# A change to a kernel

A Trainium2 kernel in raw Bass. Each change is traced through the code before it is run; then its result is given, and at the end why.

## The inputs

The reference program's inputs, by name, type and shape:

~~~text
x: float32 [4, 48, 48, 128]
L0_conv_in_proj_w: float32 [512, 128]
L0_conv_conv_w: float32 [256, 1, 3, 3]
L0_conv_conv_b: float32 [256]
L0_conv_x_proj_w: float32 [4, 40, 256]
L0_conv_dt_proj_w: float32 [4, 256, 8]
L0_conv_dt_proj_b: float32 [4, 256]
L0_conv_A_logs: float32 [1024, 16]
L0_conv_Ds: float32 [1024]
L0_conv_norm_g: float32 [256]
L0_conv_norm_b: float32 [256]
L0_conv_out_proj_w: float32 [128, 256]
L0_ffn_sigma: float32 [16]
L0_ffn_phi: float32 [4096, 16]
L0_ffn_M_u: float32 [4, 3, 128, 128]
L0_ffn_M_phi_plus: float32 [4, 16, 128, 128]
L0_ffn_M_phi_minus: float32 [4, 16, 128, 128]
L0_ffn_log_weights: float32 [4]
L0_ffn_gumbel: float32 [4]
L1_conv_fw0: float32 [128, 128, 32, 2]
L1_conv_fw1: float32 [128, 128, 32, 2]
L1_conv_w1: float32 [128, 512]
L1_conv_b1: float32 [512]
L1_conv_w2: float32 [512, 128]
L1_conv_b2: float32 [128]
L1_ffn_gate_w: float32 [64, 128]
L1_ffn_gate_b: float32 [64]
L1_ffn_weight1: float32 [64, 129, 512]
L1_ffn_weight2: float32 [64, 513, 128]
L2_conv_w_qkv: float32 [128, 384]
L2_conv_w_out: float32 [128, 128]
L2_conv_b_out: float32 [128]
L2_ffn_gate_w: float32 [64, 128]
L2_ffn_gate_b: float32 [64]
L2_ffn_weight1: float32 [64, 129, 512]
L2_ffn_weight2: float32 [64, 513, 128]
L3_conv_alpha_in: float32 [1]
L3_conv_beta_in: float32 [1]
L3_conv_W_la: float32 [128, 128]
L3_conv_b_la: float32 [128]
L3_conv_W_ga: float32 [128, 128]
L3_conv_b_ga: float32 [128]
L3_conv_W_lb: float32 [128, 128]
L3_conv_b_lb: float32 [128]
L3_conv_W_gb: float32 [128, 128]
L3_conv_b_gb: float32 [128]
L3_conv_alpha_o: float32 [1]
L3_conv_beta_o: float32 [1]
L3_conv_W_go: float32 [128, 128]
L3_conv_b_go: float32 [128]
L3_conv_W_lo: float32 [128, 128]
L3_conv_b_lo: float32 [128]
L3_ffn_router_w: float32 [128, 8]
L3_ffn_router_b: float32 [8]
L3_ffn_expert_w: float32 [8, 128, 128]
L3_ffn_expert_b: float32 [8, 128]
~~~

## The kernel

This version passes the check below. Parts that the changes do not touch are left out, as marked.

~~~python
from contextlib import ExitStack
import numpy as np
import concourse.bass as bass
from concourse import mybir
P = 128
B, H, W, C = 4, 48, 48, 128
S = H * W
T = B * S
G = T // 256
GB = G // B
HALF = S // 2
F32 = mybir.dt.float32
# ... lines 13 to 25 left out
        self.start, self.per, self.outer = self.base + self.n, per, (self.base, self.n)
# ... lines 27 to 49 left out
def layer_norm(nc, name, X, XN, eps):
    NT = 2 * G
    BY_DVE, STEP = 36, 12
# ... lines 53 to 102 left out
def norm_and_turn(nc, name, X, XN, eps, ident=None, out_of=None, stores=()):
# ... lines 104 to 106 left out
    with ExitStack() as ctx:
        def sb(n, shape):
            return ctx.enter_context(nc.sbuf_tensor(f"{name}_{n}", shape, F32))
# ... lines 110 to 112 left out
        ps = ctx.enter_context(nc.psum_tensor(name + "_ps", [P, 8, 512], F32)) if out_of is not None else None
# ... lines 114 to 124 left out
        with nc.Block() as block:
# ... lines 126 to 136 left out
            def _(dve):
                ch = Chain(dve, s["own"])
                ch.link(dve.memset(epst[:, :], eps))
                def stats(part):
                    at = slice(part * TP, (part + 1) * TP)
# ... lines 142 to 152 left out
                def scale(part):
                    at = slice(part * TP, (part + 1) * TP)
# ... lines 155 to 171 left out
            def _(act):
# ... lines 173 to 176 left out
                def root(part):
                    at = slice(part * TP, (part + 1) * TP)
# ... lines 179 to 208 left out
        ps = ctx.enter_context(nc.psum_tensor(name + "_ps", [P, 2, 512], F32))
# ... lines 210 to 252 left out
    rows = ctx.enter_context(nc.sbuf_tensor(name + "_bias", [P, total], F32R))
    ones = ctx.enter_context(nc.sbuf_tensor(name + "_ones", [P, P], F32R))
    with nc.sbuf_tensor(name + "_raw", [33, 2, total], F32) as raw, nc.sbuf_tensor(name + "_plain", [P, total], F32) as plain:
        at = [sum(widths[:i]) for i in range(len(widths))]
# ... lines 257 to 281 left out
WIN = 768
# ... lines 283 to 287 left out
def window(ap, section):
# ... lines 289 to 291 left out
    return ap.rearrange("p (h w) -> p w h", w=W)[:, n * 16:(n + 1) * 16, :]
# ... lines 293 to 298 left out
        def sb(name, shape, dt=F32):
            return ctx.enter_context(nc.sbuf_tensor("ss_" + name, shape, dt))
# ... lines 301 to 329 left out
        ps = ctx.enter_context(nc.psum_tensor("ss_ps", [P, 8, 512], F32))
# ... lines 331 to 383 left out
def project_and_convolve(nc, s, scan, b, v):
    ps, xc, y, win, wtap, XT, XTpad, xpad, rowsb, convw, convb, xpw, dsum, dtr, sz = (v[n] for n in "ps xc y win wtap XT XTpad xpad rowsb convw convb xpw dsum dtr sz".split())
    dtw, dt, dtu, ringb, ringc, rows = (v[n] for n in "dtw dt dtu ringb ringc rows".split())
# ... lines 387 to 391 left out
    def at(c):
        return slice(c * R, (c + 1) * R)
    def inside(bank):
        return ps[:, bank, 0:R].rearrange("p (h w) -> p h w", w=W)
    with nc.Block() as block:
# ... lines 397 to 409 left out
        def _(pool):
# ... lines 411 to 415 left out
            pool.tensor_copy(XTpad[:, 1:49, 1:49], XT[:, :].rearrange("p (h w) -> p h w", w=W)).then_inc(s["framed"], 1)
        @block.tensor
        def _(pe):
# ... lines 419 to 435 left out
            for c in range(ON_PE):
                if c >= 2:
                    pe.wait_ge(s["gated"], c - 1)
                for t in range(9):
                    i, j = t // 3, t % 3
                    ins = pe.matmul(ps[:, 6 + c % 2, 0:R], wtap[:, t, :], XTpad[:, 8 * c + i:8 * c + i + 8, j:j + W], start=t == 0, stop=t == 8)
# ... lines 442 to 512 left out
        def _(dve):
            ch = Chain(dve, s["conv_own"])
            for d, first in ((0, 0), (1, 8 * ON_PE)):
                dve.wait_ge(s["padded"], NCH if d == 0 else NCH + len(LATE))
                out = y[:, d, :].rearrange("p (h w) -> p h w", w=W)[:, first:H, :]
                for t in range(9):
                    i, j = t // 3, t % 3
                    tap = xpad[:, d, first + i:H + i, j:j + W]
# ... lines 521 to 530 left out
            across = rowsb[64:128, :].rearrange("p (w h) -> p h w", h=H)
            ranks = dtr[64:96, :].rearrange("p (w h) -> p h w", h=H)
            for c in range(NCH):
                dve.wait_ge(s["made"], c + 1)
                dve.tensor_copy(across[:, 8 * c:8 * c + 8, :], ps[64:128, 2 * (c % 3), 0:R].rearrange("p (h w) -> p h w", w=W)).then_inc(s["odd_kept"], 1)
                dve.wait_ge(s["even_kept"], c + 1)
                dve.tensor_copy(ranks[:, 8 * c:8 * c + 8, :], dtr[0:32, at(c)].rearrange("p (h w) -> p h w", w=W))
# ... lines 538 to 543 left out
def scan_windows(nc, s, pre, b, v):
    ps, xc, y, dtw, a_neg, zero, ident = (v[n] for n in "ps xc y dtw a_neg zero ident".split())
    drive, hid, weighed, ringb, ringc, dt, dtu, dtr, last, rows = (v[n] for n in "drive hid weighed ringb ringc dt dtu dtr last rows".split())
# ... lines 547 to 554 left out
    SIDE = 256
    side = flat[:, 1536 + WIN:1536 + WIN + SIDE]
# ... lines 557 to 580 left out
    with nc.Block() as block:
        @block.sync
        def _(sp):
            def load(ring, t, half, sem):
                k, n = SECTIONS[t // NST]
                row = 64 * (k % 2) + 32 * half + NST * (k // 2) + t % NST
# ... lines 587 to 613 left out
        def _(pe):
            def step_input(i, d, at):
                k, n = SECTIONS[i]
                weights = dtw[:, k, d * P:(d + 1) * P]
                return pe.matmul(side, weights, dtr[:, n * WIN + at:n * WIN + at + SIDE], start=True, stop=True)
            def step_sum(i, d, at):
                pe.wait_ge(s["soft"], D2 * i + d + 1)
                pe.matmul(side, ident[:, :], dt[:, i % 2, d, at:at + SIDE], start=True, stop=False, skip_group_check=True)
                return pe.matmul(side, ident[:, :], dtu[:, i % 2, d, at:at + SIDE], start=False, stop=True, skip_group_check=True)
# ... lines 623 to 627 left out
            def add_weighed(t, d, a, e):
                n = t % NST
                return pe.matmul(acc[:, d * WIN + a:d * WIN + e], ident[:, :], weighed[:, t % DEEP, d, a:e], start=n == 0 and e - a == 512, stop=n == NST - 1, skip_group_check=True)
            for t in range(STATES):
                i, n = t // NST, t % NST
                beside(t + 2)
                if 0 <= n - FIRST_Y < 3 * D2:
                    d, part = (n - FIRST_Y) // 3, (slice(0, 1), slice(1, 3), slice(3, 4))[(n - FIRST_Y) % 3]
                    for a, e, rhs in list(pieces(y[:, d, :], SECTIONS[i], d))[part]:
                        pe.matmul(acc[:, a:e], ident[:, :], rhs, start=False, stop=False, skip_group_check=True)
                pe.wait_ge(s["weighted"], t + 1)
                pe.wait_ge(s["pool_weighted"], t + 1)
                if n == 0:
# ... lines 641 to 645 left out
                    pe.matmul(ps[:, 1, :], zero[:, :], bc(zero[:, None, :], [P, 4, P]), start=True, stop=False, skip_group_check=True)
# ... lines 647 to 652 left out
        def _(act):
            def keep_step(t):
                i, stage, d, at, count = job(t)
                act.wait_ge(s["z_full"], count)
                if stage:
                    act.activation(dt[:, i % 2, d, at:at + SIDE], side, ACT.Copy).then_inc(s["z_kept"], 1)
                else:
                    act.activation(dt[:, i % 2, d, at:at + SIDE], side, ACT.Relu)
                    act.activation(dtu[:, i % 2, d, at:at + SIDE], side, ACT.Abs).then_inc(s["z_kept"], 1)
# ... lines 662 to 784 left out
def norm_gate_project(nc, s, b, v):
    ps, y, xb, over, eps, ng, nb, wout, x_out = (v[n] for n in "ps y xb over eps ng nb wout x_out".split())
# ... lines 787 to 789 left out
    def at(c):
        return slice(c * R, (c + 1) * R)
# ... lines 792 to 877 left out
ROWS_T = S // RES
# ... lines 879 to 886 left out
PART_SLOTS = tuple(TRIO * n for n in PART_TRIOS)
# ... lines 888 to 895 left out
HALF_E = C // 2
# ... lines 897 to 902 left out
        def part(name, shape, dt=F32):
# ... lines 904 to 910 left out
        ps = held.enter_context(nc.psum_tensor("fq_ps", [P, 8, 512], F32))
# ... lines 912 to 920 left out
def taps_to_bins(nc, w, x_dram, ps, U, turned, fe, fa, sign, far, far_r, mats, lags, wgt, root, taps_dram):
# ... lines 922 to 926 left out
    at = SLOTS_F * STACK + RES * NK
# ... lines 928 to 930 left out
    with ExitStack() as ctx:
        def sb(name, shape):
            return ctx.enter_context(nc.sbuf_tensor("bw_" + name, shape, F32))
# ... lines 934 to 940 left out
        with nc.Block() as block:
# ... lines 942 to 967 left out
            def _(pe):
                pe.wait_ge(s["blank"], 2)
                pe.wait_ge(s["phi_loaded"], 32)
                for kg in range(GROUPS_K):
                    for k in range(4):
                        for q in range(2):
                            ins = pe.matmul(bank(kg)[AT_IM * q:AT_IM * q + RES, k * SLOTS_F:(k + 1) * SLOTS_F], by_lag[:, :, 4 * kg + k], fa[0:ROWS_T, q, :],
                                            start=True, stop=True, skip_group_check=True)
# ... lines 976 to 978 left out
                for n in range(TRIOS):
                    if n >= 8:
                        pe.wait_ge(s["lowered"], n - 7)
                    for j in range(TRIO):
                        slot = TRIO * n + j
                        ins = pe.matmul(bank(GROUPS_K + n)[0:STACK, j * 2 * RES:(j + 1) * 2 * RES], taps[:, slot, :], fe[:, slot, :],
                                        start=True, stop=True, skip_group_check=True)
# ... lines 986 to 1013 left out
            def _(dve):
                ch = Chain(dve, s["own"])
                for rows in (slice(32, 64), slice(96, 128)):
# ... lines 1017 to 1049 left out
def to_bins(nc, w, ps, U, turned, fe, fa, mats, lags, wgt, bins_dram, mats_dram):
# ... lines 1051 to 1071 left out
    with ExitStack() as ctx:
# ... lines 1073 to 1089 left out
        with nc.Block() as block:
            @block.tensor
            def _(pe):
# ... lines 1093 to 1096 left out
                def turn(ph, cg):
                    pair, first, slots = ph // 2, PART_SLOTS[0] * (ph % 2), PART_SLOTS[ph % 2]
                    for r in range(2):
                        bank_free(turned_at(ph, cg, r))
                    for c in range(8):
                        for r in range(2):
                            rows = slice(ROWS_T * r, ROWS_T * (r + 1))
                            for q in range(2):
                                ins = pe.matmul(bank(turned_at(ph, cg, r))[AT_IM * q:AT_IM * q + RES, c * slots:(c + 1) * slots],
                                                flat[rows, RES * pair:RES * (pair + 1), 8 * cg + c], fa[rows, q, first:first + slots],
                                                start=True, stop=True, skip_group_check=True)
                            if c == 7:
                                ins.then_inc(s["made"], 1)
                def bin_slots(ph, i):
                    n = binned_at(ph, i)
                    bank_free(n)
                    for j in range(TRIO):
                        for r in range(2):
                            at = (2 * j + r) * 2 * RES
                            ins = pe.matmul(bank(n)[:, at:at + 2 * RES], ax[:, TRIO * i + j, r, :], fe[:, PART_SLOTS[0] * (ph % 2) + TRIO * i + j, :],
                                            start=True, stop=True, skip_group_check=True)
# ... lines 1118 to 1173 left out
            def _(sp):
                def store_mats(n):
                    if n:
                        sp.wait_ge(s["cut_low"], PIECES * n)
                    for i, (wide, thin) in enumerate(((mats[2], lags[2]), (mats[2], lags[2]), (mats[3], lags[3]))):
                        rows, few = slice(TAPS * i, TAPS * (i + 1)), slice(STACK + LAGS * i, STACK + LAGS * (i + 1))
# ... lines 1180 to 1203 left out
STRETCH = (4, 3, 3, 4, 3, 3, 4, 3)
PARTS_Y = tuple(a + b for a, b in zip(STRETCH[0::2], STRETCH[1::2]))
def mix_bins(nc, w, bins_dram, taps_dram, mats_dram, prod_dram, back_dram):
# ... lines 1207 to 1212 left out
    def quads_of(stretch):
        first = sum(STRETCH[:stretch])
        return range(first, first + STRETCH[stretch])
# ... lines 1216 to 1219 left out
    with ExitStack() as ctx:
        def sb(name, shape, dt=F32):
            return ctx.enter_context(nc.sbuf_tensor("mb_" + name, shape, dt))
# ... lines 1223 to 1227 left out
        ps = ctx.enter_context(nc.psum_tensor("mb_ps", [P, 8, 512], F32))
        s = Signals(nc, "mb", "blank taps_loaded bins_loaded arranged " + " ".join(f"chunk{n}" for n in range(2 * CHUNKS_H)) + " made by_act by_dve multiplied prod_act prod_dve stored0 stored1 stored2 stored3 turned_loaded inverted back_act back_dve back_stored")
        stored = [s[f"stored{y}"] for y in range(4)]
        chunk_loaded = [s[f"chunk{n}"] for n in range(2 * CHUNKS_H)]
        def load_mats(eng, n, chunk):
            part = slice(chunk * PIECE, (chunk + 1) * PIECE)
# ... lines 1234 to 1243 left out
        def keep_fills(eng, copy, sem, c, h, stretch, odd):
            for n in (4 * stretch + odd, 4 * stretch + 2 + odd):
                eng.wait_ge(s["made"], filled(c, h, n) + 1)
                if n == odd and c:
                    eng.wait_ge(s["multiplied"], 4 * (2 * c + h - 1))
                copy(*fill_part(h, n)).then_inc(sem, 1)
        def keep_products(eng, copy, sem, block_, y):
            eng.wait_ge(s["multiplied"], 4 * block_ + y + 1)
# ... lines 1252 to 1259 left out
        with nc.Block() as block:
            @block.tensor
            def _(pe):
                def fill(c, h, n):
# ... lines 1264 to 1266 left out
                    for e in range(2):
                        first = (h * HALF_E + 2 * n + e) * P
                        ins = pe.matmul(ps[:, n % 4, e * COLS:(e + 1) * COLS], mats[:, first:first + P], taps[:, c % 2, :], start=True, stop=True, skip_group_check=True)
                    ins.then_inc(s["made"], 1)
                def multiply(c, h, stretch):
# ... lines 1272 to 1279 left out
                    for q in quads_of(stretch):
                        at = (q - part_of(y)[0]) * HALF_E
                        for m in range(2):
                            for g in range(4):
                                n = 4 * q + g
                                ins = pe.matmul(ps[32 * g:32 * g + 8, 4 + y % 2, at:at + HALF_E], bins[:, c % 2, n, 1 - m:3 - m, :].rearrange("p m b -> p (m b)"),
                                                mix[:, h, 2 * n + m, :], start=m == 0, stop=m == 1, skip_group_check=True)
                    if stretch % 2:
                        ins.then_inc(s["multiplied"], 1)
                def invert(c, j):
# ... lines 1290 to 1293 left out
                    pe.matmul(ps[0:TALL, 6 + j % 2, :], fi[:, j, :], prod_t[:, j, :], start=True, stop=True, skip_group_check=True).then_inc(s["inverted"], 1)
# ... lines 1295 to 1315 left out
            def _(pool):
                for c in range(TRIOS):
                    pool.wait_ge(s["bins_loaded"], 16 * (c + 1))
                    if c >= 2:
                        pool.wait_ge(s["multiplied"], 4 * (2 * c - 2))
                    def into(m):
# ... lines 1322 to 1324 left out
                    pool.tensor_copy(into(1), source(0))
                    pool.tensor_copy(into(2), source(1))
                    pool.tensor_scalar(into(0), source(1), -1.0, None, ALU.mult).then_inc(s["arranged"], 1)
# ... lines 1328 to 1423 left out
def from_bins(nc, w, back_dram, x_dram, out_dram):
    HALF_R = RES // 2
    STEP, RING_Z = 3, 3
    STEPS = HALF_R // STEP
    with ExitStack() as ctx:
        def sb(name, shape):
            return ctx.enter_context(nc.sbuf_tensor("fb_" + name, shape, F32))
        ff, X = sb("ff", [PART_ROWS[0], 2, 32]), sb("x", [P, HALF_R, B, C])
        Z = sb("z", [PART_ROWS[0], RING_Z, 2, 2, STEP, B * C])
        ps = ctx.enter_context(nc.psum_tensor("fb_ps", [P, 8, 512], F32))
# ... lines 1434 to 1438 left out
        with nc.Block() as block:
            @block.sync
            def _(sp):
                def load(n):
                    if n >= RING_Z:
                        sp.wait_ge(s["made"], STEP * (n - RING_Z + 1))
                    for half in range(2):
                        for u in range(2):
                            first = HALF_R * u + STEP * n
                            rows = back_dram[first:first + STEP, PART_ROWS[0] * half:PART_ROWS[0] * half + PART_ROWS[half], :].rearrange("i p x -> p i x")
                            sp.dma_start(Z[0:PART_ROWS[half], n % RING_Z, half, u, :, :], rows).then_inc(s[loaded[n % RING_Z]], 16)
# ... lines 1450 to 1465 left out
            def _(pe):
                pe.wait_ge(s["fetched"], 16 * (1 + 2 * B))
                for i in range(HALF_R):
# ... lines 1469 to 1473 left out
                    for u in range(2):
                        for half in range(2):
                            first = ROWS_T * u + 32 * (1 - half)
                            ins = pe.matmul(ps[first:first + 32, i % 8, :], ff[0:PART_ROWS[half], half, :], Z[0:PART_ROWS[half], n % RING_Z, half, u, i % STEP, :], start=True, stop=True, skip_group_check=True)
# ... lines 1478 to 1485 left out
NF = H // 2 + 1
NR = B * H
PAIRS = H // 2
NW = 5
def fourier_mixer(nc, X, xn_dram, w):
    with ExitStack() as ctx:
        def sb(name, shape, dt=F32):
            return ctx.enter_context(nc.sbuf_tensor("ff_" + name, shape, dt))
# ... lines 1494 to 1498 left out
        with ExitStack() as inner:
            def part(name, shape):
                return inner.enter_context(nc.sbuf_tensor("ff_" + name, shape, F32))
            ident, dft, idft = part("ident", [P, P]), part("dft", [2 * W, 6 * NF]), part("idft", [4 * NF, 2 * W])
            weights = part("weights", [P, NF, 2, C])
            early, late = part("early", [P, 3 * NF * NR]), part("late", [P, 2 * PAIRS * 2 * C])
            spectrum = early[:, :].rearrange("c (m f r) -> c m f r", m=3, f=NF)
            modes = early[0:4 * NF, 0:6 * 4 * C].rearrange("m (u r c) -> m u r c", u=6, r=4)
            rows = late[0:2 * W, 0:2 * PAIRS * C].rearrange("w (u q c) -> w u q c", u=2, q=PAIRS)
# ... lines 1508 to 1516 left out
def transform_rows(nc, name, axis, xn_dram, dft, rows, spectrum, fw, weights, fetched):
    with ExitStack() as ctx:
        ps = ctx.enter_context(nc.psum_tensor(name + "_ps", [P, 8, 512], F32))
# ... lines 1520 to 1523 left out
        with nc.Block() as block:
            @block.sync
            def _(sp):
                def fetch(b):
                    img = xn_dram[b * S:(b + 1) * S, :]
                    for half in range(2):
                        if b >= 2:
                            sp.wait_ge(s["made"], 8 * (b - 2) + 4 + 4 * half)
                        part = slice(half * PAIRS // 2, (half + 1) * PAIRS // 2)
                        if axis == 0:
                            src = img.rearrange("(q p) c -> p q c", q=PAIRS)
                            sp.dma_start(rows[:, b % 2, part, :], src[:, part, :]).then_inc(loaded[2 * (b % 2) + half], 16)
                        else:
                            src = img.rearrange("(h u q) c -> u h q c", h=H, u=2)
                            for u in range(2):
                                sp.dma_start(rows[u * H:(u + 1) * H, b % 2, part, :], src[u, :, part, :]).then_inc(loaded[2 * (b % 2) + half], 16)
# ... lines 1540 to 1558 left out
            def _(act):
                for b in range(B):
                    for n in range(8):
                        act.wait_ge(s["made"], b * 8 + n + 1)
                        at = b * H + 6 * n
# ... lines 1564 to 1567 left out
        ps = ctx.enter_context(nc.psum_tensor(name + "_ps", [P, 8, 512], F32))
# ... lines 1569 to 1588 left out
def inverse_rows(nc, name, axis, idft, ident, mixed, modes, HT):
    GROUPS = B * PAIRS // 4
    with ExitStack() as ctx:
        ps = ctx.enter_context(nc.psum_tensor(name + "_ps", [P, 8, 512], F32))
        s = Signals(nc, name, "turned kept made added")
        with nc.Block() as block:
            @block.tensor
            def _(pe):
# ... lines 1597 to 1603 left out
                def back(g):
# ... lines 1605 to 1607 left out
                    for r in range(4):
                        ins = pe.matmul(ps[:, 4 + g % 4, r * 2 * W:(r + 1) * 2 * W], modes[:, g % 6, r, :], idft[:, :], start=True, stop=True)
# ... lines 1610 to 1624 left out
            def _(dve):
                for g in range(GROUPS):
# ... lines 1627 to 1630 left out
                    else:
                        out = HT[:, b * S:(b + 1) * S].rearrange("c (h u q) -> c q u h", h=H, u=2)[:, 4 * n:4 * n + 4, :, :]
# ... lines 1633 to 1636 left out
        def sb(name, shape):
            return ctx.enter_context(nc.sbuf_tensor("mlp_" + name, shape, F32))
# ... lines 1639 to 1641 left out
        ps = ctx.enter_context(nc.psum_tensor("mlp_ps", [P, 8, 512], F32))
# ... lines 1643 to 1682 left out
NE = 64
# ... lines 1684 to 1693 left out
        def sb(n, shape, dt=F32):
            return ctx.enter_context(nc.sbuf_tensor(f"{name}_{n}", shape, dt))
# ... lines 1696 to 1708 left out
def expert_weights(nc, name, w, X, XN, weights, ident, pooled, slots, loaded):
# ... lines 1710 to 1712 left out
    per = len(chunks) // B
    with ExitStack() as ctx:
        def sb(n, shape):
            return ctx.enter_context(nc.sbuf_tensor(f"{name}_{n}", shape, F32))
# ... lines 1717 to 1723 left out
        ps = ctx.enter_context(nc.psum_tensor(name + "_ps", [P, 8, 512], F32))
# ... lines 1725 to 1731 left out
        with nc.Block() as block:
# ... lines 1733 to 1739 left out
            def _(dve):
                ch = Chain(dve, s["own"])
                ch.link(dve.memset(eps[:, :], 1e-5))
                def stats(part):
                    at = slice(part * TP, (part + 1) * TP)
# ... lines 1745 to 1755 left out
                def scale(part):
                    at = slice(part * TP, (part + 1) * TP)
# ... lines 1758 to 1789 left out
            def _(act):
                def scale(part):
                    at = slice(part * TP, (part + 1) * TP)
# ... lines 1793 to 1795 left out
                def root(part):
                    at = slice(part * TP, (part + 1) * TP)
# ... lines 1798 to 1806 left out
                def store(i):
                    b, g, ng = chunks[i]
                    half = slice(b % 2 * NE, b % 2 * NE + NE)
                    act.wait_ge(s["made"], i + 1)
                    act.activation(weights[half, b // 2, (g - b * GB) * 256:(g - b * GB + ng) * 256], ps[half, 3 + i % 3, 0:ng * 256], ACT.Identity, bias=gate_b[half, :]).then_inc(s["stored"], 1)
# ... lines 1812 to 1830 left out
            def _(pe):
# ... lines 1832 to 1841 left out
                def gates(i):
# ... lines 1843 to 1848 left out
                for i in range(len(chunks)):
                    turn(i)
                    if i:
                        gates(i - 1)
                gates(len(chunks) - 1)
# ... lines 1854 to 1859 left out
        ps = ctx.enter_context(nc.psum_tensor(name + "_ps", [P, 8, 512], F32))
# ... lines 1861 to 1898 left out
def expert_layers(nc, name, w, pooled, outs, slots, loaded):
    NG = NE // GE
    SLOTS = len(loaded)
    with ExitStack() as ctx:
        def sb(n, shape):
            return ctx.enter_context(nc.sbuf_tensor(f"{name}_{n}", shape, F32))
        b1, flat = sb("b1", [P, NE, 4]), sb("flat", [P, 2, 512])
        pre, hid, ident = sb("pre", [P, 2, 4, GE, ROWS_E]), sb("hid", [P, 2, 4, GE, ROWS_E]), sb("ident", [P, P])
        ps = ctx.enter_context(nc.psum_tensor(name + "_ps", [P, 6, 512], F32))
        s = Signals(nc, name, "start made flat_ready turned biased hid_ready done stored")
        with nc.Block() as block:
# ... lines 1910 to 1917 left out
            def _(pe):
                def first(g):
# ... lines 1920 to 1940 left out
                first(0)
                pe.wait_ge(s["start"], 32)
                for g in range(NG + 1):
# ... lines 1944 to 1947 left out
                    if g + 1 < NG:
                        first(g + 1)
# ... lines 1950 to 1988 left out
def scatter_tokens(nc, name, w, weights, outs, X):
    with ExitStack() as ctx:
        def sb(n, shape):
            return ctx.enter_context(nc.sbuf_tensor(f"{name}_{n}", shape, F32))
        rows, b2 = sb("rows", [P, NPAIR, C]), sb("b2", [P, C])
        ps = ctx.enter_context(nc.psum_tensor(name + "_ps", [P, 8, 512], F32))
        s = Signals(nc, name, "loaded moved0 moved1 rows_ready made added")
        with nc.Block() as block:
            @block.sync
            def _(sp):
                for half in range(2):
                    sp.dma_start(b2[half * NE:half * NE + NE, :], w["b2"]).then_inc(s["loaded"], 16)
# ... lines 2001 to 2005 left out
            def _(pe):
                for i in range(NPAIR * 5):
# ... lines 2008 to 2012 left out
                    for m in range(4 if n < 4 else 2):
                        for h in range(2):
                            half = slice(h * NE, h * NE + NE)
                            ins = pe.matmul(ps[:, (2 * i + h) % 8, m * C:(m + 1) * C], tile_of(weights[half, pair, :], 4 * n + m), rows[half, pair, :], start=True, stop=True)
# ... lines 2017 to 2037 left out
        def sb(n, shape, dt=F32):
            return ctx.enter_context(nc.sbuf_tensor("at_" + n, shape, dt))
# ... lines 2040 to 2062 left out
        ps = ctx.enter_context(nc.psum_tensor("at_ps", [P, 8, 512], F32))
# ... lines 2064 to 2138 left out
def project_heads(nc, s, vv, fetched):
    ps, high, xb, qk, vn, ssq, scale, wqkv, squares = (vv[n] for n in "ps high xb qk vn ssq scale wqkv squares".split())
    R = R_ORDER
    HALF_S = S // 2
    with nc.Block() as block:
# ... lines 2144 to 2172 left out
        def _(dve):
# ... lines 2174 to 2189 left out
            lower(QUERIES, slice(0, S))
            invert(KEYS)
            ch.link(dve.tensor_scalar(high[:, KEYS, 0:HALF_S], qk[:, KEYS, 0:HALF_S], scale[:, 1:2], None, ALU.mult))
            lower(KEYS, slice(0, HALF_S))
            dve.wait_ge(s["rounded"], 1)
            lower(KEYS, slice(HALF_S, S))
def maxima_groups():
    return [(t, h, u) for t in range(NT_) for h in range(2) for u in range(NCH)]
def maxima_due(p):
    pairs = NCH * NT_ // 2
    first, last = 5, pairs - 3
    total = 2 * NT_ * NCH
    return 0 if p < first else min(total, (p - first + 1) * total // (last - first))
def pair_of_heads(nc, s, pair, build, vv, following, fetched):
    ps, packs, high, qk, top, neg, topT, ident, max_dram = (vv[n] for n in "ps packs high qk top neg topT ident max_dram".split())
    v, OT, kept, inv, probs, xb, xt_dram, added, ones_v = (vv[n] for n in "v OT kept inv probs xb xt_dram added ones_v".split())
    R = R_ORDER
    HALF_R = R // 2
# ... lines 2208 to 2216 left out
        at = (2 * build + h) * DH
        for kind, rows in ROWS.items():
# ... lines 2219 to 2221 left out
    def tiles():
        return [(2 * h + a, h, slice(HALF_R * a, HALF_R * (a + 1))) for h in range(2) for a in range(2)]
    def divide(eng, c):
        for n, h, part in tiles():
            at, rows = (2 * pair + h) * DH, slice(DH * n, DH * (n + 1))
            ins = eng.tensor_tensor(OT[at:at + DH, c * R + part.start:c * R + part.stop], kept[rows, 0, :], inv[rows, :], ALU.mult)
        ins.then_inc(s["divided"], 1)
    def divide_in_turn(pool, c):
        for n, h, part in tiles():
            at, rows = (2 * pair + h) * DH, slice(DH * n, DH * (n + 1))
# ... lines 2232 to 2237 left out
    with nc.Block() as block:
        @block.tensor
        def _(pe):
# ... lines 2241 to 2264 left out
            def apply(n):
# ... lines 2266 to 2269 left out
                for tile, h, part in tiles():
                    ins = pe.matmul(acc[DH * tile:DH * (tile + 1), 0, :], v[:, j, 2 * pair + h, :], probs[:, n % 4, h, part],
                                    start=j == 0, stop=j == NT_ - 1, skip_group_check=True)
                ins.then_inc(s["used"], 1)
            def sum_up(p):
                j = p % PAIRS_J
                pe.wait_ge(s["added"], p + 1)
                for tile, h, part in tiles():
                    ins = pe.matmul(acc[DH * tile:DH * (tile + 1), 1, :], ones_v[:, :], added[:, p % 2, h, part],
                                    start=False, stop=j == PAIRS_J - 1, skip_group_check=True)
# ... lines 2280 to 2382 left out
                sp.dma_start(max_dram, topT[0:2 * NT_, :]).then_inc(s["stored"], 16)
                sp.wait_ge(s["stored"], 16)
                sp.dma_start(packs[96:97, build, QUERIES, :, :].rearrange("a h s -> a (h s)").bitcast(F32), max_dram.rearrange("(a m) p -> a (m p)", a=1)).then_inc(s["placed"], 16)
                sp.wait_ge(s["placed"], 16)
def global_norm(nc, name, V, alpha, beta, scale, shift):
    with ExitStack() as ctx:
        def sb(n, shape):
            return ctx.enter_context(nc.sbuf_tensor(f"{name}_{n}", shape, F32))
        a, bt, sums, sq, total = sb("a", [P, 1]), sb("bt", [P, 1]), sb("sums", [P, 1]), sb("sq", [P, 4]), sb("total", [P, 1])
        mean, var, over, junk, eps = sb("mean", [P, 1]), sb("var", [P, 1]), sb("over", [P, P]), sb("junk", [P, T // 4]), sb("eps", [P, 1])
        neg = sb("neg", [P, 1])
        ps = ctx.enter_context(nc.psum_tensor(name + "_ps", [P, 2, 512], F32))
        load_all(nc, name + "_load", [(a[:, :], spread(alpha, 1)), (bt[:, :], spread(beta, 1))])
        s = Signals(nc, name, "own summed mean_ready squared total_ready var_ready rooted")
        flat = V[:, :, :, :].rearrange("p g t c -> p (g t c)")
        with nc.Block() as block:
            @block.vector
            def _(dve):
                ch = Chain(dve, s["own"])
                dve.memset(over[:, :], 1.0 / (T * C))
                dve.memset(eps[:, :], 1e-5)
                ch.link(dve.tensor_reduce(sums[:, :], flat, AX.X, ALU.add))
                dve.sem_inc(s["summed"], 1)
                dve.wait_ge(s["mean_ready"], 1)
                ch.link(dve.tensor_copy(mean[:, :], ps[:, 0, 0:1]))
                dve.tensor_scalar(neg[:, :], mean[:, :], -1.0, None, ALU.mult).then_inc(s["summed"], 1)
                dve.wait_ge(s["squared"], 4)
                dve.tensor_reduce(total[:, :], sq[:, :], AX.X, ALU.add).then_inc(s["total_ready"], 1)
                dve.wait_ge(s["var_ready"], 1)
                ch.link(dve.tensor_copy(var[:, :], ps[:, 1, 0:1]))
                dve.sem_inc(s["total_ready"], 1)
                dve.wait_ge(s["rooted"], 1)
                ch.link(dve.reciprocal(var[:, :], var[:, :]))
                ch.link(dve.tensor_tensor(scale[:, :], var[:, :], a[:, :], ALU.mult))
                ch.link(dve.scalar_tensor_tensor(shift[:, :], neg[:, :], scale[:, :], bt[:, :], ALU.mult, ALU.add))
            @block.tensor
            def _(pe):
                pe.wait_ge(s["summed"], 1)
                pe.matmul(ps[:, 0, 0:1], over[:, :], sums[:, :], start=True, stop=True).then_inc(s["mean_ready"], 1)
                pe.wait_ge(s["total_ready"], 1)
                pe.matmul(ps[:, 1, 0:1], over[:, :], total[:, :], start=True, stop=True).then_inc(s["var_ready"], 1)
            @block.scalar
            def _(act):
                act.wait_ge(s["summed"], 2)
                for n in range(4):
                    act.activation(junk[:, :], flat[:, n * (T // 4):(n + 1) * (T // 4)], ACT.Square, bias=neg[:, :], accum_out=sq[:, n:n + 1]).then_inc(s["squared"], 1)
                    act.wait_ge(s["squared"], n + 1)
                act.wait_ge(s["total_ready"], 2)
                act.activation(var[:, :], var[:, :], ACT.Sqrt, bias=eps[:, :]).then_inc(s["rooted"], 1)
        s.end()
def triangle(nc, X, k_dram, w):
    with ExitStack() as ctx:
        def sb(n, shape):
            return ctx.enter_context(nc.sbuf_tensor("tr_" + n, shape, F32))
        ident = sb("ident", [P, P])
        wab, wo = sb("wab", [P, 512]), sb("wo", [P, 2, C])
        zs, zb, ks, kb = sb("zs", [P, 1]), sb("zb", [P, 1]), sb("ks", [P, 1]), sb("kb", [P, 1])
        load_all(nc, "tr_load", [(ident[:, :], w["ident"]), (wab[:, :], w["wab"]), (wo[:, :, :], w["wo"])])
        ones, (bab, bo) = bias_rows(nc, ctx, "tr_b", [w["bab"], w["bo"]])
        ZT = sb("zt", [P, T])
        with nc.sbuf_tensor("tr_z", [P, G, 2, C], F32) as Z:
            layer_norm(nc, "tr_ln", X, Z, 1e-6)
            global_norm(nc, "tr_gz", Z, w["alpha_in"], w["beta_in"], zs, zb)
            with nc.Block() as block:
                @block.vector
                def _(dve):
                    zf = Z[:, :, :, :].rearrange("p g t c -> p (g t c)")
                    dve.tensor_scalar(zf, zf, zs[:, :], zb[:, :], ALU.mult, ALU.add)
            transpose_tokens(nc, "tr_tr", Z, lambda g: ZT[:, bass.ds(g * 256, 256)].rearrange("c (p t) -> c t p", t=2), ident)
        K = sb("k", [P, G, 2, C])
        triangle_products(nc, ZT, wab, bab, ones, k_dram, K)
        global_norm(nc, "tr_gk", K, w["alpha_o"], w["beta_o"], ks, kb)
        triangle_output(nc, ZT, K, ks, kb, wo, bo, ones, ident, X)
PAIRS = H // 2
GAP = 64
def triangle_products(nc, ZT, wab, bab, ones, k_dram, K):
    CHANNELS = C // 2
    GROUPS_C = CHANNELS // 8
    BUSY = GAP + W
    with ExitStack() as ctx:
# ... lines 2463 to 2476 stand in the diff
                pool.memset(zimg[:, :, W:GAP], 0.0).then_inc(s["cleared"], 1)
            @block.scalar
            def _(act):
                def stage(b):
                    if b:
                        act.wait_ge(s["projected"], b * PAIRS)
                    act.activation(zimg[:, :, 0:W], ZT[:, b * S:(b + 1) * S].rearrange("c (h w) -> c h w", h=H), ACT.Copy).then_inc(s["staged"], 1)
# ... lines 2484 to 2496 stand in the diff
                        gate(b * PAIRS + p)
                    if b + 1 < B:
                        stage(b + 1)
                    for n in range(0, GROUPS_C, 2):
                        keep(b, n)
            @block.vector
            def _(dve):
                def multiply(b, p):
                    m = b * PAIRS + p
                    dve.wait_ge(s["gated"], m + 1)
                    if b and p == 0:
# ... lines 2508 to 2519 stand in the diff
                        multiply(b, p)
                    for n in range(1, GROUPS_C, 2):
                        keep(b, n)
            @block.tensor
            def _(pe):
# ... lines 2525 to 2531 stand in the diff
                def products(b, n):
# ... lines 2533 to 2542 stand in the diff
                for b in range(B):
# ... lines 2544 to 2550 stand in the diff
            def _(sp):
                for b in range(B):
                    sp.wait_ge(s["kept_act"], (b + 1) * GROUPS_C // 2)
                    sp.wait_ge(s["kept_dve"], (b + 1) * GROUPS_C // 2)
                    for half in range(2):
                        sp.dma_start(k_dram[b * S:(b + 1) * S, CHANNELS * half:CHANNELS * (half + 1)].rearrange("(i j) c -> i j c", i=H), kimg[GAP * half:GAP * half + H, :, :]).then_inc(s[f"stored{b}"], 16)
                    sp.wait_ge(s[f"stored{b}"], 32)
                    sp.dma_start(K[:, b * GB:(b + 1) * GB, :, :], k_dram[b * S:(b + 1) * S, :].rearrange("(g p t) c -> p g t c", p=P, t=2)).then_inc(s["loaded"], 16)
                sp.wait_ge(s["loaded"], 16 * B)
        s.end()
def triangle_output(nc, ZT, K, ks, kb, wo, bo, ones, ident, X):
    with ExitStack() as ctx:
        def sb(n, shape):
            return ctx.enter_context(nc.sbuf_tensor("to_" + n, shape, F32))
        U = 4
        stage, turned, gate, prod = sb("stage", [P, U, 2, C]), sb("turned", [P, U, 2, P]), sb("gate", [P, U, 256]), sb("prod", [P, U, 256])
        ps = ctx.enter_context(nc.psum_tensor("to_ps", [P, 2 * U, 512], F32))
        s = Signals(nc, "to", "staged turned kept made gated own added")
        with nc.Block() as block:
            @block.vector
            def _(dve):
                ch = Chain(dve, s["own"])
                def scale(g):
                    if g >= U:
                        dve.wait_ge(s["turned"], g - U + 1)
                    dve.tensor_scalar(stage[:, g % U, :, :], K[:, g, :, :], ks[:, :], kb[:, :], ALU.mult, ALU.add).then_inc(s["staged"], 1)
                def add(g):
                    u = g % U
                    dve.wait_ge(s["gated"], g + 1)
                    ch.link(dve.tensor_tensor(prod[:, u, :], gate[:, u, :], ps[:, U + u, 256:512], ALU.mult))
                    out = X[:, g, :, :].rearrange("p t c -> p (t c)")
                    dve.tensor_tensor(out, out, prod[:, u, :], ALU.add).then_inc(s["added"], 1)
                for g in range(2):
                    scale(g)
                for g in range(G):
                    if g + 2 < G:
                        scale(g + 2)
                    add(g)
            @block.tensor
            def _(pe):
                def turn(g):
                    pe.wait_ge(s["staged"], g + 1)
                    if g >= U:
                        pe.wait_ge(s["kept"], g - U + 1)
                    for t in range(2):
                        ins = pe.transpose(ps[:, g % U, t * P:(t + 1) * P], stage[:, g % U, t, :], ident[:, :])
                    ins.then_inc(s["turned"], 1)
                def project(g):
                    u = g % U
                    if g >= U:
                        pe.wait_ge(s["added"], g - U + 1)
                    pe.matmul(ps[:, U + u, :], ones[:, :], bo, start=True, stop=False, skip_group_check=True)
                    for t in range(2):
                        pe.matmul(ps[:, U + u, t * C:(t + 1) * C], ZT[:, g * 256 + t:(g + 1) * 256:2], wo[:, 0, :], start=False, stop=True, skip_group_check=True)
                    pe.wait_ge(s["kept"], g + 1)
                    for t in range(2):
                        ins = pe.matmul(ps[:, U + u, (2 + t) * C:(3 + t) * C], turned[:, u, t, :], wo[:, 1, :], start=False, stop=True, skip_group_check=True)
                    ins.then_inc(s["made"], 1)
                turn(0)
                for g in range(G):
                    if g + 1 < G:
                        turn(g + 1)
                    project(g)
            @block.scalar
            def _(act):
                def keep(g):
                    act.wait_ge(s["turned"], g + 1)
                    if g >= U:
                        act.wait_ge(s["made"], g - U + 1)
                    act.activation(turned[:, g % U, :, :].rearrange("c t p -> c (t p)"), ps[:, g % U, 0:256], ACT.Copy).then_inc(s["kept"], 1)
                def gates(g):
                    act.wait_ge(s["made"], g + 1)
                    if g >= U:
                        act.wait_ge(s["added"], g - U + 1)
                    act.activation(gate[:, g % U, :], ps[:, U + g % U, 0:256], ACT.Sigmoid).then_inc(s["gated"], 1)
                keep(0)
                for g in range(G):
                    if g + 1 < G:
                        keep(g + 1)
                    gates(g)
        s.end()
NX = 8
# ... lines 2633 to 2637 left out
def top2_experts(nc, X, w):
    with ExitStack() as ctx:
        def sb(n, shape):
            return ctx.enter_context(nc.sbuf_tensor("moe_" + n, shape, F32))
# ... lines 2642 to 2644 left out
        gates = sb("gates", [P, 2 * G, NX])
# ... lines 2646 to 2650 left out
        ps = ctx.enter_context(nc.psum_tensor("moe_ps", [P, 8, 512], F32))
        logits_of_tokens(nc, ps, XT, router, router_b, ident, gates, blocks, w["eb"])
        route(nc, gates)
        mix_experts(nc, ctx, ps, X, XT, ident, gates, blocks, ew, ew_high, ew_low)
def logits_of_tokens(nc, ps, XT, router, router_b, ident, gates, blocks, eb):
    def chunks_in(n):
        return range(GROUP * n, min(GROUP * (n + 1), CHUNKS_T))
    with nc.sbuf_tensor("lg_kept", [P, GROUPS_T, CHUNK], F32) as kept:
        s = Signals(nc, "lg", "blank made kept turned gated diagonal")
        with nc.Block() as block:
            @block.tensor
            def _(pe):
                pe.wait_ge(s["blank"], 2)
                for n in range(GROUPS_T):
                    for c in chunks_in(n):
                        at = 32 * (c % GROUP)
                        ins = pe.matmul(ps[at:at + NX, n, :], router[:, :], XT[:, CHUNK * c:CHUNK * (c + 1)], start=True, stop=True, skip_group_check=True)
# ... lines 2668 to 2681 left out
            def _(dve):
                dve.memset(ps[:, 0:GROUPS_T, :], 0.0).then_inc(s["blank"], 1)
                dve.memset(blocks[:, :, :], 0.0).then_inc(s["blank"], 1)
                for n in range(GROUPS_T):
                    g = len(chunks_in(n))
                    dve.wait_ge(s["turned"], n + 1)
                    out = gates[:, 16 * n:16 * n + GROUP * g, :].rearrange("p (g t) e -> p t g e", t=GROUP)
# ... lines 2689 to 2697 left out
def mix_experts(nc, ctx, ps, X, XT, ident, gates, blocks, ew, ew_high, ew_low):
    PAIRS_T, QUADS_T = G, G // 2
    tiles = X.rearrange("p g t c -> p (g t) c")
# ... lines 2701 to 2703 left out
    sums = ctx.enter_context(nc.sbuf_tensor("moe_sums", [P, 2, 2, C], F32))
# ... lines 2705 to 2714 left out
    with nc.Block() as block:
        @block.tensor
        def _(pe):
            for n in range(GROUPS_T):
                rows = rows_in(n)
                ins = pe.transpose(ps[0:rows, n, 0:P], gates[:, 16 * n:16 * n + rows // NX, :].rearrange("p t e -> p (t e)"), ident[:, :])
                ins.then_inc(s["turned"], 1)
            pe.wait_ge(s["kept_t"], GROUPS_T)
            for i in range(QUADS_T):
# ... lines 2724 to 2726 left out
                pe.matmul(quad_bank(i), gates_t[0:rows, n, :], blocks[0:rows, 4 * (i % 4):4 * (i % 4) + 4, :].rearrange("p t c -> p (t c)"),
                          start=True, stop=True, skip_group_check=True).then_inc(s["bias_made"], 1)
# ... lines 2729 to 2742 left out
        def _(act):
# ... lines 2744 to 2746 left out
            def scale(v, t):
                act.wait_ge(s["made"], 4 * v + 2 * t + 2)
                at_least(act, s["halved"], 2 * (v - 2) + t + 1)
                for e in range(SHARE):
                    gate = gates[:, 2 * v + t, SHARE + e:SHARE + e + 1]
# ... lines 2752 to 2787 left out
        def _(dve):
            def weigh(v):
                for e in range(SHARE):
                    for t in range(2):
# ... lines 2792 to 2796 left out
                        ins = dve.scalar_tensor_tensor(out, expert_bank(v, t, 0)[:, e * C:(e + 1) * C], gates[:, 2 * v + t, e:e + 1], out, ALU.mult, ALU.add)
# ... lines 2798 to 2816 left out
def route(nc, gates):
    n = 2 * G
    with ExitStack() as ctx:
        def sb(name, shape):
            return ctx.enter_context(nc.sbuf_tensor("rt_" + name, shape, F32))
# ... lines 2822 to 2825 left out
        with nc.Block() as block:
            @block.vector
            def _(dve):
# ... lines 2829 to 2836 left out
                ch.link(dve.tensor_reduce(top[:, :], gates[:, :, :], AX.X, ALU.max))
                first_of(gates[:, :, :], top)
                ch.link(dve.tensor_copy(mask[:, :, :], equal[:, :, :]))
                ch.link(dve.scalar_tensor_tensor(rest[:, :, :], mask[:, :, :], LOWEST, gates[:, :, :], ALU.mult, ALU.add))
# ... lines 2841 to 2843 left out
                dve.tensor_tensor(gates[:, :, :], gates[:, :, :], wide(top), ALU.subtract).then_inc(s["centred"], 1)
                dve.wait_ge(s["exp_ready"], 1)
                ch.link(dve.tensor_tensor(gates[:, :, :], gates[:, :, :], mask[:, :, :], ALU.mult))
                ch.link(dve.tensor_reduce(top[:, :], gates[:, :, :], AX.X, ALU.add))
                ch.link(dve.reciprocal(top[:, :], top[:, :]))
                ch.link(dve.tensor_tensor(gates[:, :, :], gates[:, :, :], wide(top), ALU.mult))
            @block.scalar
            def _(act):
                act.wait_ge(s["centred"], 1)
                act.activation(gates[:, :, :], gates[:, :, :], ACT.Exp).then_inc(s["exp_ready"], 1)
# ... lines 2854 to 2859 left out
    x1, x2, rows, channels, maxima = scratch("x1", [T, C]), scratch("x2", [T, C]), scratch("rows", [T, C]), scratch("channels", [P, T + S]), scratch("maxima", [2 * NT_, P])
# ... lines 2861 to 2884 left out
        length, rows = around * RES, np.arange(ROWS_T >> n)
# ... lines 2886 to 2914 left out
def layout(inputs):
# ... lines 2916 to 2924 left out
    rows = [xp[(e, e + 2), DTR + NST * t:DTR + NST * (t + 1)].reshape(2 * NST, 256) for e in range(2) for t in range(2)]
# ... lines 2926 to 2952 left out
    turn = 2 * np.pi * (np.outer(np.arange(W), np.arange(NF)) % W) / W
    cos, sin = np.cos(turn), np.sin(turn)
    sin[:, [0, NF - 1]] = 0
    both = np.full(NF, 2.0)
    both[[0, NF - 1]] = 1
    stage["l1_conv"] = {
        "fw0": turned(f("fw0")[:, :, :NF], (2, 0, 3, 1), NF * P, 2 * C),
        "fw1": turned(f("fw1")[:, :, :NF], (2, 0, 3, 1), NF * P, 2 * C),
        "dft": np.kron(np.eye(2), np.concatenate([sin, cos, -sin], 1) / np.sqrt(W)).astype(np.float32),
        "idft": np.kron(np.eye(2), np.concatenate([cos * both, -sin * both], 1).T / np.sqrt(W)).astype(np.float32),
# ... lines 2963 to 2992 left out
def kernel(**inputs):
# ... lines 2994 to 3013 left out
    return result.results[0]["out"].reshape(B, H, W, C)
~~~

## The check

Each version is built for the chip and then run in the instruction-level simulator with its race detector on. The run must end, and the outputs must be finite and agree with the reference within bounds. A version can fail by a data race, a semaphore race, a deadlock, NaN or inf, wrong values, a read of memory that it has not written, or a refusal by the build. The simulator fills memory that was never written with NaN and refuses most reads of bytes that still belong to an earlier tile.

## Change 1, to the kernel above

~~~diff
--- before.py
+++ after.py
@@ -2463,14 +2463,18 @@
         def sb(name, shape):
             return ctx.enter_context(nc.sbuf_tensor("tp_" + name, shape, F32))
         zimg, gates = sb("zimg", [P, H, GAP]), sb("gates", [P, 4, 2, C])
-        ab, kimg = sb("ab", [W, 2, H, C]), sb("kimg", [BUSY, H, CHANNELS])
+        ab, kimg = sb("ab", [BUSY, 2, H, CHANNELS]), sb("kimg", [BUSY, H, CHANNELS])
         ps = ctx.enter_context(nc.psum_tensor("tp_ps", [P, 8, 512], F32))
         s = Signals(nc, "tp", "cleared blank staged projected gated multiplied made kept_act kept_dve stored0 stored1 stored2 stored3 loaded")
         flat = zimg[:, :, :].rearrange("p h w -> p (h w)")
         def halves(bank):
             return ps[:, bank, :].rearrange("w (n m c) -> w n m c", n=2, m=2)
         def made_of(n):
-            return ps[0:BUSY, 4 + n % 4, 0:8 * H].rearrange("i (c j) -> i j c", c=8)
+            return ps[0:BUSY, 4 + n % 4, 0:8 * H].rearrange("i (p c j) -> i j p c", p=2, c=4)
+        def kept_at(n):
+            return kimg[:, :, :].rearrange("i j (p k) -> i j p k", p=2)[:, :, :, 4 * n:4 * n + 4]
+        def of_part(ap, part):
+            return ap.rearrange("w n (s p k) -> w n s p k", s=2, p=2)[:, :, :, part, :]
         with nc.Block() as block:
             @block.gpsimd
             def _(pool):
@@ -2484,13 +2488,13 @@
                 def gate(m):
                     act.wait_ge(s["projected"], m + 1)
                     if m >= 4:
-                        act.wait_ge(s["multiplied"], 2 * (m - 3))
+                        act.wait_ge(s["multiplied"], 4 * (m - 3))
                     act.activation(gates[0:BUSY, m % 4, :, :], halves(m % 4)[0:BUSY, :, 0, :], ACT.Sigmoid).then_inc(s["gated"], 1)
                 def keep(b, n):
                     act.wait_ge(s["made"], b * GROUPS_C + n + 1)
                     if b and n == 0:
                         act.wait_ge(s[f"stored{b - 1}"], 32)
-                    act.activation(kimg[:, :, 8 * n:8 * n + 8], made_of(n), ACT.Copy).then_inc(s["kept_act"], 1)
+                    act.activation(kept_at(n), made_of(n), ACT.Copy).then_inc(s["kept_act"], 1)
                 stage(0)
                 for b in range(B):
                     for p in range(PAIRS):
@@ -2508,12 +2512,14 @@
                         dve.wait_ge(s["made"], b * GROUPS_C)
                     for half in range(2):
                         at = slice(GAP * half, GAP * half + W)
-                        dve.tensor_tensor(ab[0:W, :, 2 * p + half, :], gates[at, m % 4, :, :], halves(m % 4)[at, :, 1, :], ALU.mult).then_inc(s["multiplied"], 1)
+                        for part in range(2):
+                            into = ab[GAP * part:GAP * part + W, :, 2 * p + half, :].rearrange("w n (s k) -> w n s k", s=2)
+                            dve.tensor_tensor(into, of_part(gates[at, m % 4, :, :], part), of_part(halves(m % 4)[at, :, 1, :], part), ALU.mult).then_inc(s["multiplied"], 1)
                 def keep(b, n):
                     dve.wait_ge(s["made"], b * GROUPS_C + n + 1)
                     if b and n == 1:
                         dve.wait_ge(s[f"stored{b - 1}"], 32)
-                    dve.tensor_copy(kimg[:, :, 8 * n:8 * n + 8], made_of(n)).then_inc(s["kept_dve"], 1)
+                    dve.tensor_copy(kept_at(n), made_of(n)).then_inc(s["kept_dve"], 1)
                 dve.memset(ps[32:GAP, 4:8, :], 0.0).then_inc(s["blank"], 1)
                 for b in range(B):
                     for p in range(PAIRS):
@@ -2525,7 +2531,7 @@
                 def project(b, p):
                     m = b * PAIRS + p
                     if m >= 4:
-                        pe.wait_ge(s["multiplied"], 2 * (m - 3))
+                        pe.wait_ge(s["multiplied"], 4 * (m - 3))
                     out = ps[0:BUSY, m % 4, :]
                     pe.matmul(out, flat[:, 2 * GAP * p:2 * GAP * p + BUSY], wab[:, :], start=True, stop=False)
                     pe.matmul(out, ones[:, 0:BUSY], bab, start=False, stop=True).then_inc(s["projected"], 1)
@@ -2533,10 +2539,12 @@
                     m = b * GROUPS_C + n
                     if m >= 4:
                         pe.wait_ge(s["kept_act"] if m % 2 == 0 else s["kept_dve"], m // 2 - 1)
-                    for c in range(8):
-                        for half in range(2):
-                            channel, at = CHANNELS * half + 8 * n + c, GAP * half
-                            ins = pe.matmul(ps[at:at + H, 4 + n % 4, c * H:(c + 1) * H], ab[0:W, 0, :, channel], ab[0:W, 1, :, channel], start=True, stop=True, skip_group_check=True)
+                    for c in range(4):
+                        for part in range(2):
+                            for side in range(2):
+                                rows, at = slice(GAP * part, GAP * part + W), GAP * side
+                                channel, column = CHANNELS // 2 * side + 4 * n + c, 4 * part + c
+                                ins = pe.matmul(ps[at:at + H, 4 + n % 4, column * H:(column + 1) * H], ab[rows, 0, :, channel], ab[rows, 1, :, channel], start=True, stop=True, skip_group_check=True)
                     ins.then_inc(s["made"], 1)
                 pe.wait_ge(s["cleared"], 1)
                 pe.wait_ge(s["blank"], 1)
@@ -2544,7 +2552,7 @@
                     pe.wait_ge(s["staged"], b + 1)
                     for p in range(PAIRS):
                         project(b, p)
-                    pe.wait_ge(s["multiplied"], 2 * PAIRS * (b + 1))
+                    pe.wait_ge(s["multiplied"], 4 * PAIRS * (b + 1))
                     for n in range(GROUPS_C):
                         products(b, n)
             @block.sync
~~~

### Trace

1. Hunks in order.
   - Allocation: `ab` goes from `[W, 2, H, C]` to `[BUSY, 2, H, CHANNELS]`. `made_of` gains a `p` axis; `kept_at` and `of_part` are new.
   - ScalarE `gate`: the wait on `multiplied` goes from 2 to 4 per pair. `keep` writes `kept_at(n)`.
   - VectorE `multiply`: two multiplies per half become four, each incrementing `multiplied`. `keep` writes `kept_at(n)`.
   - TensorE `project`: the wait becomes `4 * (m - 3)`.
   - TensorE `products`: the loop becomes `c` in 4, `part` in 2, `side` in 2. Operands come from partitions 0 or 64 of `ab`; the output is bank `4 + n % 4`.
   - TensorE main loop: the wait becomes `4 * PAIRS * (b + 1)`.

2. Sizes. H = W = 48, C = 128, CHANNELS = 64, GAP = 64, BUSY = 112, PAIRS = 24, GROUPS_C = 8, B = 4. Old `ab` took 2·48·128·4 = 49152 bytes per partition; the new one takes 2·48·64·4 = 24576. Space shrinks, so no sum is needed.

3. Does the channel split stay consistent? `of_part` reads channel 64s + 32·part + k as `[48, 2, 2, 32]`, and `into` places it at index 32s + k on partitions `GAP * part` onward. `products` reads `CHANNELS // 2 * side + 4 * n + c`, so for n = 0, c = 0, part = 1, side = 1 it reads index 32 on partitions 64 to 111, which is channel 96. For n = 7, c = 3, the index is 32·side + 31, in range. The output column is `4 * part + c`, and `made_of` reads 384 columns as `(p c j)`, so p selects 192-column halves. `kept_at` puts it at `kimg` index 32·part + 4n + c on partitions 64·side onward. The unchanged store sends partitions 64·half to channels 64·half onward: channel 96 lands at 64 + 32. The mapping is right.

4. Are the new VectorE operands legal? Each multiply has one SBUF input (`gates[at]`) and one PSUM input (`halves(m % 4)[at]`), which the Trainium skill's PSUM page allows, since at most one tensor input may come from PSUM. Both inputs start at partition 0 or 64, as before. The output starts at 0 or 64 and covers 48 partitions, ending at 111 of 112. Each has three free dimensions at most (2, 2, 32), and the kept copies have (48, 2, 4). Nothing fails here.

5. Do the semaphore counts balance? Per pair, `multiplied` rises by 2 halves × 2 parts = 4. At m = 4, `gate` and `project` wait for 4, meaning pair 0 is finished and its bank and gate slot are free. At m = 50 they wait for 188 = 4·47, meaning pairs 0 to 46. At m = 95 they wait for 368 = 4·92, pairs 0 to 91. Before products of image 0 the wait is 96 = 4·24, and of image 3 it is 384. All increments come from VectorE alone. Every threshold is reachable.

6. Is `ab` overwritten while TensorE still reads it? `if b and p == 0` leads to `dve.wait_ge(s["made"], b * GROUPS_C)`, so image 1's first write waits for `made` = 8. The last matmul of each group carries that increment, and the Trainium skill's TensorE page says matmuls complete in program order. Both parts are written before the wait of step 5 releases `products`. Partitions 48 to 63 of `ab` are never written, but the operands stop at 47 and resume at 64. The reuse is closed.

7. Is the evacuated PSUM region written? `made_of` reads partitions 0 to 111. Outputs cover 0 to 47 and 64 to 111; 48 to 63 are zeroed by `dve.memset(ps[32:GAP, 4:8, :], 0.0)`, and TensorE waits for `blank`. Each matmul is a complete group with `start=True, stop=True`, so clearing has_written bits in a shared bank loses no partial sum.

8. What do the four matmuls of one `c` do on the array? Take n = 0, c = 0, in issue order:
   - part 0, side 0: array rows from 0, output partitions 0 to 47, bank 4, columns 0 to 47.
   - part 0, side 1: rows from 0, output partitions 64 to 111, bank 4, columns 0 to 47.
   - part 1, side 0: rows from 64, output partitions 0 to 47, bank 4, columns 192 to 239.
   - part 1, side 1: rows from 64, output partitions 64 to 111, bank 4, columns 192 to 239.

   In the version before, `ab[0:W, ...]` fed every product, so there was one row tile and the two outputs differed by column tile. Now row tiles 0 and 64 alternate within one bank.

9. Does anything order the two row tiles? `products` has no wait between its matmuls; only the last carries `made`. In-order start and completion does not keep them apart: the TensorE page says matmuls on distinct row groups run concurrently, starting about 4 ns apart. The PSUM page says different row tiles cannot access the same PSUM bank at the same time, that software must synchronise them, and that such writes of one tiling mode into one bank × quadrant raise a collision. The first and third matmuls share bank 4 and the quadrants of partitions 0 to 47; disjoint columns do not help. The suspicion stands.

10. Does it persist through the loop? For n = 3 the bank is 7, and for n = 7 it is again 7; each group has the same alternation for all four values of c. `column` separates addresses only, and `4 + n % 4` does not depend on `part`. In contrast, `scatter_tokens` prints bank `(2 * i + h) % 8` for its two row halves, and `to_bins` prints `bank(turned_at(ph, cg, r))`, with `r` in the bank choice.

11. Weighing. Mapping, counts, space and initialisation agree. The fault left is unsynchronised writes to one PSUM bank from row tiles 0 and 64, first met in image 0, group 0, and repeated in every group. Values would otherwise be right, so a PSUM bank conflict reported as a race is the expected first failure. The residual doubt is whether the detector models concurrent row tiles.

Verdict before the run: it fails with a data race (chance of passing: 14 in 100).

### Result

The version failed with a data race.

~~~text
PsumBankConflict: PSUM bank conflict (core 0): PE WRITE(tp_ps) and the earlier PE WRITE(tp_ps) both use PSUM bank 4, partitions 0-31, and nothing orders them: the earlier instruction is PE instruction #36497 and engine PE is only synchronized with PE instructions through #36496. PSUM collision: two Tensor Engine matmuls from different row tiles (stationary operands at SBUF partitions 0 and 64, tiling mode 64x64) write the same PSUM bank quadrant (partitions 0-47 and 0-47) without ordering. The PE array runs different row tiles of one tiling mode concurrently; on trn2 this is NRT error 1004 (PSUM_COLLISION) at 4 or more fp32 columns per matmul and silently wrong sums at 1-2 columns.
Prior Instruction I-62584 :  PE Matmult wait:S[tp_multiplied]>=96 out=[dt.float32@tp_ps_set+2048:[[4096, 48], [1, 48]]] in=[dt.float32@tp_ab_set+3072:[[6144, 48], [64, 48]], dt.float32@tp_ab_set:[[6144, 48], [64, 48]]] start_tensor_calc=True stop_tensor_calc=True tile_size=(64, 64) tile_position=(0, 0) 
Current Instruction I-62586 :  PE Matmult out=[dt.float32@tp_ps_set+2240:[[4096, 48], [1, 48]]] in=[dt.float32@tp_ab_set+396288:[[6144, 48], [64, 48]], dt.float32@tp_ab_set+393216:[[6144, 48], [64, 48]]] start_tensor_calc=True stop_tensor_calc=True tile_size=(64, 64) tile_position=(64, 0) 
~~~

## Trying a fix

Steps 8 and 9 found it: the message's stationary partitions 0 and 64 are `part` 0 and 1, and tp_ps+2048 and +2240 are columns 0 and 192 of bank 4. A repair must give each `part` its own bank while keeping both row tiles.

~~~diff
--- before.py
+++ after.py
@@ -2471,5 +2471,6 @@
             return ps[:, bank, :].rearrange("w (n m c) -> w n m c", n=2, m=2)
         def made_of(n):
-            return ps[0:BUSY, 4 + n % 4, 0:8 * H].rearrange("i (p c j) -> i j p c", p=2, c=4)
+            first = 4 + 2 * (n % 2)
+            return ps[0:BUSY, first:first + 2, 0:4 * H].rearrange("i p (c j) -> i j p c", c=4)
         def kept_at(n):
             return kimg[:, :, :].rearrange("i j (p k) -> i j p k", p=2)[:, :, :, 4 * n:4 * n + 4]
@@ -2538,12 +2539,12 @@
                 def products(b, n):
                     m = b * GROUPS_C + n
-                    if m >= 4:
-                        pe.wait_ge(s["kept_act"] if m % 2 == 0 else s["kept_dve"], m // 2 - 1)
+                    if m >= 2:
+                        pe.wait_ge(s["kept_act"] if m % 2 == 0 else s["kept_dve"], m // 2)
                     for c in range(4):
                         for part in range(2):
                             for side in range(2):
                                 rows, at = slice(GAP * part, GAP * part + W), GAP * side
-                                channel, column = CHANNELS // 2 * side + 4 * n + c, 4 * part + c
-                                ins = pe.matmul(ps[at:at + H, 4 + n % 4, column * H:(column + 1) * H], ab[rows, 0, :, channel], ab[rows, 1, :, channel], start=True, stop=True, skip_group_check=True)
+                                channel, bank = CHANNELS // 2 * side + 4 * n + c, 4 + 2 * (n % 2) + part
+                                ins = pe.matmul(ps[at:at + H, bank, c * H:(c + 1) * H], ab[rows, 0, :, channel], ab[rows, 1, :, channel], start=True, stop=True, skip_group_check=True)
                     ins.then_inc(s["made"], 1)
                 pe.wait_ge(s["cleared"], 1)
~~~

Row tile 0 now writes only banks 4 and 6, row tile 64 only 5 and 7. The ring shrinks to two groups, so group m waits for the copy of m - 2: count m // 2, as 4 for m = 8 and m = 9, always reachable. The memset still covers all four banks. The copies now read two banks with three free dimensions; a fault there, hidden until now, is the small remaining risk. Chance of passing: 90 in 100.

The patched version passed the check.

The patched version passed, so separate banks per `part` cure the reported fault and hide no second one from this check; it was not run on a chip. No run tested a hunk alone. "A repair must give each `part` its own bank" is too strong: a wait that orders the two row tiles would also do. The patch gives up ring depth, two groups in flight instead of four.

## Why change 1 failed

The deciding rule is on the Trainium skill's PSUM page: different row tiles of one tiling mode may not write one bank × quadrant unsynchronised, and disjoint columns do not help. Before the change every product read `ab[0:W, ...]`, which is one row tile, so queue order was enough.

The fault is one that a chip would meet too: at 48 columns per matmul the page gives error 1004 (not run).

The trace in hindsight. Steps 8 and 9 decided it, and they hold: the list of four matmuls showed the two row tiles alternating in one bank.

Step 1 is false in one place: "two multiplies per half become four". The code had one multiply per half and has two after the change; it is two per pair that become four, as step 5 counts.

The result settles step 11's doubt whether the detector models concurrent row tiles: it does. Step 10's contrast with `to_bins` rests in part on `turned_at`, whose definition is left out; the finding does not depend on it.

To carry over. When a change moves some matmul operands to another start partition, list the row tile and the PSUM bank of each neighbouring matmul: two row tiles writing one bank quadrant with no wait between them can collide, even in disjoint columns.
